# A change to a kernel

A Trainium2 kernel in raw Bass. Each change is traced through the code before it is run; then its result is given, and at the end why.

## The inputs

From the reference program:

~~~python
kernel_name = 'mk_flamingo_gated_d2_seqx_r4_67ae4e'
~~~

The reference program's inputs, by name, type and shape:

~~~text
x: float32 [16, 128, 256]
ctx_1024: float32 [16, 128, 256]
mask_BxS_ik0: int32 [16, 128]
g_xattn: float32 [2]
g_ffn: float32 [2]
L0_xattn_Wq: float32 [256, 256]
L0_xattn_bq: float32 [256]
L0_xattn_Wk: float32 [256, 256]
L0_xattn_bk: float32 [256]
L0_xattn_Wv: float32 [256, 256]
L0_xattn_bv: float32 [256]
L0_xattn_Wo: float32 [256, 256]
L0_xattn_bo: float32 [256]
L0_ffn_Wg: float32 [16, 256]
L0_ffn_W1: float32 [16, 256, 256]
L0_ffn_W2: float32 [16, 128, 256]
L0_ffn_Ws1: float32 [256, 512]
L0_ffn_Ws2: float32 [256, 256]
L1_xattn_Wq: float32 [256, 256]
L1_xattn_bq: float32 [256]
L1_xattn_Wk: float32 [256, 256]
L1_xattn_bk: float32 [256]
L1_xattn_Wv: float32 [256, 256]
L1_xattn_bv: float32 [256]
L1_xattn_Wo: float32 [256, 256]
L1_xattn_bo: float32 [256]
L1_ffn_router_w: float32 [256, 8]
L1_ffn_router_b: float32 [8]
L1_ffn_W1: float32 [8, 256, 1024]
L1_ffn_b1: float32 [8, 1024]
L1_ffn_W2: float32 [8, 1024, 256]
L1_ffn_b2: float32 [8, 256]
~~~

## The kernel

This version passes the check below. Parts that the changes do not touch are left out, as marked.

~~~python
from contextlib import ExitStack
import concourse.bass as bass
from concourse import mybir
F32 = mybir.dt.float32
BF16 = mybir.dt.bfloat16
I32 = mybir.dt.int32
U16 = mybir.dt.uint16
ALU = mybir.AluOpType
ACT = mybir.ActivationFunctionType
AX = mybir.AxisListType
P = 128
T = 16
D = 256
KT = D // P
# ... lines 15 to 20 left out
STAIR = 96 + P
WORK = 11472
# ... lines 23 to 34 left out
TAG = 4
SLAB = (KT * 2 * F0 + D, F1 + (F1 // P // 2) * D)
class Tile:
    def __init__(self, r, off, unroll=2):
        self.r, self.off, self.unroll = r, off, unroll
    def plus(self, k):
        return Tile(self.r, self.off + k, self.unroll)
    @property
    def v(self):
        return self.unroll * self.r + self.off
    @property
    def par(self):
        return self.off % 2
    @property
    def half(self):
        return self.unroll // 2 * self.r + self.off // 2
    @property
    def quarter(self):
        assert self.unroll == 4
        return self.r + self.off // 4
def at(ap, i):
    return ap[:, bass.ds(i, 1), :].rearrange("p a d -> p (a d)")
def need(eng, sem, v):
    if isinstance(v, int) and v <= 0:
        return
    eng.wait_ge(sem, v)
def known(eng, t, offsets):
    if not isinstance(t.v, int):
        for k in offsets:
            eng.lower_val(t.v + k)
def column(ap, first, r, last, width):
    return ap[:, first:first + last + width][:, bass.ds(r, width)]
class Experts:
# ... lines 68 to 71 left out
    def bounded(self, value, scale):
        return self.nc.s_assert_within(value, 0, self.most * scale,
                                       skip_runtime_bounds_check_because="the table holds expert numbers, clamped when it is made")
    def fetch(self, table, j):
        self.eng.reg_load(self.loaded, table[0:1, bass.ds(j.v, 4)])
# ... lines 77 to 80 left out
    def last(self, scale, back=1):
        return self.bounded(self.eng.snap(self.kept[back - 1]), scale)
class Gate:
    def __init__(self, eng, passed):
        self.eng, self.passed, self.count, self.trips = eng, passed, 0, 1
    def __call__(self, *waits):
        for sem, v in waits:
            need(self.eng, sem, v)
        if not all(isinstance(v, int) for _, v in waits):
            self.eng.sem_inc(self.passed, 1)
            self.count += self.trips
    def close(self):
        if self.count:
# ... lines 94 to 100 stand in the diff
        return [(step, half, step) for half in range(2)]
    if step < 8:
        return [(step + step // 7, half, T + step) for half in range(2)]
    return [ALONE[step]] if step in ALONE else []
def inside(t, k):
# ... lines 106 to 117 stand in the diff
def tiles(eng, n, first, last, step, gate=None, unroll=2):
    trips = (n - first - last) // unroll
    assert first + unroll * trips + last == n
    for i in range(first):
        step(Tile(0, i, unroll))
    if gate:
        gate.trips = trips
    if trips:
        with eng.Fori(0, trips) as r:
            for i in range(unroll):
                step(Tile(r, first + i, unroll))
    if gate:
        gate.trips = 1
    for i in range(n - last, n):
        step(Tile(0, i, unroll))
def build(nc, A, out):
    with ExitStack() as ctx:
        def sb(name, shape, dt=F32):
            return ctx.enter_context(nc.sbuf_tensor(name, shape, dt))
        def sem(name):
            return ctx.enter_context(nc.semaphore(name))
        def sem2(name):
            return [sem(f"{name}{i}") for i in range(2)]
# ... lines 141 to 165 left out
        blank = sb("blank", [P, 2 * D + 2 * TAG], BF16)
# ... lines 167 to 183 left out
        work = sb("work", [P, WORK])
        used = [0]
        def part(cols):
            v = work[:, used[0]:used[0] + cols]
            used[0] += cols
# ... lines 189 to 191 left out
        stage = part(SLAB[1])
        shared_cols = used[0]
        kbd = [part(KT * 2 * P).rearrange("p (m a t) -> p m a t", m=KT, a=2) for _ in range(2)]
        probT = [part(GH * P) for _ in range(4)]
        qT = [part(KT * P) for _ in range(2)]
        vpad = [part(H // 2 * VB) for _ in range(2)]
        ctxT = [part(KT * P) for _ in range(2)]
        oT = part(KT * P)
# ... lines 200 to 210 stand in the diff
        used[0] = shared_cols
        rtmp = [part(48 * 16) for _ in range(4)]
        rsmall = part(16 * T)
        used[0] = shared_cols - SLAB[1]
# ... lines 215 to 218 left out
        assert used[0] <= shared_cols
        used[0] = 0
        rows_tagged = [part(2 * (D + TAG)) for _ in range(2)]
# ... lines 222 to 224 left out
        row_tags = [v.rearrange("p (i d) -> p i d", i=2)[:, :, D:D + TAG] for v in rows_tagged]
# ... lines 226 to 232 left out
        assert F0 * 2 == D
# ... lines 234 to 238 left out
        assert used[0] <= WORK
        n = T * SLAB[0]
        both1 = arena[:].rearrange("p (s h f) -> p s h f", s=T, h=2)
        whi = [arena[:, 0:n].rearrange("p (s f) -> p s f", s=T), both1[:, :, 0, :]]
        wlo = [arena[:, n:2 * n].rearrange("p (s f) -> p s f", s=T), both1[:, :, 1, :]]
        o = 2 * T * SLAB[0]
        xT = arena[:, o:o + T * 4 * P].rearrange("p (t c) -> p t c", t=T)
        o += T * 4 * P
        NS = KT * 2 * FS + KT * D
        shi, slo = arena[:, o:o + NS], arena[:, o + NS:o + 2 * NS]
        o += 2 * NS
        sstage = arena[:, o:o + 2 * NS].bitcast(F32)
        o += 2 * NS
        logit = arena[:, o:o + 2 * T * 16].bitcast(F32)
        assert o <= 10 * 2 * SLAB[1]
        o = 6 * 2 * SLAB[1]
        qmask = arena[:, o:o + 2 * T * P].bitcast(I32)
        bias32 = arena[:, o + 2 * T * P:o + 2 * T * P + 8 * D].bitcast(F32)
        o = 7 * 2 * SLAB[1] + SLAB[1]
# ... lines 258 to 270 left out
        xg = [nc.dram_tensor(f"xg{L}", [EXPERTS[L] * REGION + SPARE[L] * P, w], dt, kind="Internal").ap()
              for L, (w, dt) in enumerate(((2 * D, BF16), (D + TAG, I32)))]
        y = nc.dram_tensor("y0", [SLOT_TILES[0] * P, D], F32, kind="Internal").ap()
        const_in = sem("const_in")
        cf_in, cb_in, stairs_in, gate_in, mask_in = sem("cf_in"), sem("cb_in"), sem("stairs_in"), sem("gate_in"), sem("mask_in")
        wat_in = {n: sem("wat_in_" + n) for n in "qkvo"}
        bv_in = sem("bv_in")
        ctx_in, x_in = sem2("ctx_in"), sem2("x_in")
        stage_in = sem2("stage_in")
        sw_in = sem("sw_in")
        zero_set, zero_out = sem("zero_set"), sem("zero_out")
        set_ok, half_set = sem("set_ok"), sem("half_set")
        ones_ok = sem("ones_ok")
        st_ok, mv_ok, ve_ok, rstd_ok, xn_ok, pe_T, xnT_ok = (
            sem2(s) for s in ("st_ok", "mv_ok", "ve_ok", "rstd_ok", "xn_ok", "pe_T", "xnT_ok"))
        pe_k, pe_v, pe_q = sem("pe_k"), sem("pe_v"), sem("pe_q")
        k_ok, v_ok, q_ok = sem("k_ok"), sem("v_ok"), sem("q_ok")
        bias_ok, row_ok, qrow_ok = sem("bias_ok"), sem("row_ok"), sem("qrow_ok")
        pe_s, mx_ok, mh_ok, ml_ok, pe_mt, mt_ok = (sem(s) for s in ("pe_s", "mx_ok", "mh_ok", "ml_ok", "pe_mt", "mt_ok"))
# ... lines 290 to 296 stand in the diff
        picked, both_ok, pe_rank, rank_read, pair_ok = (
            sem(s) for s in ("picked", "both_ok", "pe_rank", "rank_read", "pair_ok"))
        expo_ok, m_ok, slot_ok, tail_ok = (sem(s) for s in ("expo_ok", "m_ok", "slot_ok", "tail_ok"))
        tail_out = sem2("tail_out")
        xthi_ok, xt_ok, index_ok = sem("xthi_ok"), sem("xt_ok"), sem("index_ok")
        scattered = sem2("scattered")
        sh_up, sh_sig, sh_h, sh_hi, sh_lo, sh_dn, sh_x = (
            sem("sh_" + s) for s in ("up", "sig", "h", "hi", "lo", "dn", "x"))
        sws_ok = sem("sws_ok")
        ex = [{s: sem(f"ex{L}_{s}") for s in
               ("rows0", "rows1", "pe_rT", "rT", "up", "upb", "sig", "h", "ha", "hi", "lo", "dn", "y") + (() if L else ("out0", "out1"))}
              for L in range(2)]
        got = sem("got")
        blank_ok, code_ok, less_ok, fade_ok, tag_ok = (sem(s) for s in ("blank_ok", "code_ok", "less_ok", "fade_ok", "tag_ok"))
        tags_read, same_ok, inverse_ok, weight_ok, scaled = (
            sem(s) for s in ("tags_read", "same_ok", "inverse_ok", "weight_ok", "scaled"))
        added = [sem(f"added{i}") for i in range(4)]
        half_ok, cx_ok = sem("half_ok"), sem("cx_ok")
        now_ok = sem("now_ok")
        b2_in = sem("b2_in")
        stored = sem2("stored")
        gate_sem = {e: sem("gate_" + e) for e in ("act", "dve", "pe", "pool", "sp")}
        def fill_tails(eng, L, first, n, done):
            regs = [eng.alloc_register(f"tail{L}_{first}_{i}") for i in range(4)]
            for e in range(first, first + n, 4):
                eng.reg_load(regs, tail[0:1, e:e + 4])
                for r in regs:
                    after = nc.s_assert_within(eng.snap(r), 0, EXPERTS[L] * REGION - P,
                                               skip_runtime_bounds_check_because="a region has P rows more than tokens")
                    eng.dma_start(xg[L][bass.ds(after, P), :], blank[:].bitcast(I32) if L else zeros).then_inc(done, 16)
        block = ctx.enter_context(nc.Block())
        @block.sync
        def _(sp):
            small = [(wr[:].rearrange("p k e -> p (k e)"), A["wr"]), (b1[:], A["b1"]),
                     (rb[:], A["L1_ffn_router_b"].partition_broadcast(P))]
            assert len(small) == SMALL
            def load_x(t):
                sp.dma_start(at(x, t.v), A["x"][bass.ds(t.v, 1)].rearrange("a p d -> (a p) d")).then_inc(x_in[t.par], 16)
            def load_ctx(L, t):
                n = t.plus(T * L)
                need(sp, pe_v, n.v - 1)
                sp.dma_start(ctxT[t.par], A["ctxT"][bass.ds(t.v, 1)].rearrange("a p d -> (a p) d")).then_inc(ctx_in[t.par], 16)
            def load_stage(L, step):
                for tile, half, n in staged(L, step):
# ... lines 341 to 352 stand in the diff
            def store(t):
                need(sp, x_ok, t.v + T + 1)
                sp.dma_start(out[bass.ds(t.v * P, P), :], at(x, t.v)).then_inc(stored[t.par], 16)
            def load_bias(L):
                need(sp, bias_ok, 2 * L)
                sp.dma_start(bias32, A[f"bias{L}"].partition_broadcast(P)).then_inc(bv_in, 16)
            load_x(Tile(0, 0))
            sp.dma_start(cf[:], A["cf"]).then_inc(cf_in, 16)
# ... lines 361 to 363 left out
            sp.dma_start(cb[:].bitcast(U16), A["cb"]).then_inc(cb_in, 16)
            sp.dma_start(stairs.bitcast(U16), A["stairs"]).then_inc(stairs_in, 16)
            load_wat(0, "q")
            sp.dma_start(gates[:], A["gates"].partition_broadcast(P)).then_inc(gate_in, 16)
# ... lines 368 to 374 left out
            for L in range(2):
# ... lines 376 to 381 left out
                def attend(t, L=L):
                    if not isinstance(t.v, int) or t.v + 2 < T:
# ... lines 384 to 389 left out
                    if L == 0 and t.v in AHEAD:
                        load_ahead_stage(t.v)
                    if L == 0 and t.v == 3:
                        sp.dma_start(sstage, A["shared_w"]).then_inc(sw_in, 16)
                    some = SPARE[L] * P // T
                    if isinstance(t.v, int) and t.v == 0:
                        sp.wait_ge(zero_set, 1)
                    if L and isinstance(t.v, int) and t.v == 0:
# ... lines 398 to 400 left out
                    if L and inside(t, -3):
# ... lines 402 to 406 left out
                sp.wait_ge(x_ok, T * (L + 1))
# ... lines 408 to 420 left out
                def row_of(J, i, L=L):
                    r = sp.value_load(tile_row[0:1, bass.ds(2 * J.v + i, 1)])
                    return nc.s_assert_within(r, 0, EXPERTS[L] * REGION + (SPARE[L] - 1) * P,
                                              skip_runtime_bounds_check_because="the table is clamped when it is made")
                def load_rows(J, L=L, s=s, row_of=row_of):
                    if L and not isinstance(J.v, int):
# ... lines 427 to 431 left out
                    for i in range(2):
                        sp.dma_start((rows_in if L else rows0)[J.par][:, i, :], xg[L][bass.ds(row_of(J, i), P), :]).then_inc(s[f"rows{J.par}"], 16)
                def load_ahead(J, L=L, load_rows=load_rows):
                    if not isinstance(J.v, int) or J.v + 2 < SLOT_TILES[L] // 2:
# ... lines 436 to 438 left out
                if L == 0:
                    sp.wait_ge(sh_up, T)
                    load_bias(1)
                    sp.dma_start(qmask, A["qmask"].partition_broadcast(P)).then_inc(mask_in, 16)
                if L:
                    sp.wait_ge(code_ok, 1)
                    sp.dma_start(b2, A["L1_ffn_b2"].rearrange("e d -> (e d)").partition_broadcast(P).rearrange("p (e d) -> p e d", e=8)).then_inc(b2_in, 16)
# ... lines 446 to 449 left out
        def _(pool):
# ... lines 451 to 454 left out
            pool.memset(blank[:, 2 * D:2 * D + 2 * TAG], 0.0).then_inc(half_set, 1)
# ... lines 456 to 459 left out
            def split_lo(L, step):
                for tile, half, n in staged(L, step):
                    c = slab_half(L, half)
                    pool.wait_ge(hi_ok[half], n + 1)
                    if L and tile == 7:
# ... lines 465 to 474 stand in the diff
                pool.tensor_tensor(slo[:, c], sstage[:, c], shi[:, c], ALU.subtract).then_inc(sws_ok, 1)
            def fetch(t):
                gate((got, 32 * t.v), (cx_ok, t.v))
                pool.tensor_copy(slot_now[:].unsqueeze(2), slot[:, :, bass.ds(t.v, 1)]).then_inc(now_ok, 1)
                gate((now_ok, t.v + 1))
                for c in range(2):
                    pool.indirect_dma_start(ygot[c], None, y,
                                            bass.IndirectOffsetOnAxis(ap=slot_now[:, c:c + 1], axis=0)).then_inc(got, 16)
            def low_rows(L, t):
                n = t.plus(T * L)
                gate((xshi_ok, n.v + 1))
                pool.tensor_tensor(xs[t.par][:, D:2 * D], xr, xs[t.par][:, 0:D], ALU.subtract).then_inc(xs_ok, 1)
            def low_turned(t):
                need(pool, xnT_ok[1], t.v + 1)
                gate((xthi_ok, t.v + 1))
                pool.tensor_tensor(at(xT, t.v)[:, KT * P:], xnT[2 + t.par], at(xT, t.v)[:, 0:KT * P], ALU.subtract).then_inc(xt_ok, 1)
            def shared_low(t):
                pool.wait_ge(sh_hi, t.v + 1)
                pool.tensor_tensor(sh_hlo[t.par], sh_hid[t.par], sh_hhi[t.par], ALU.subtract).then_inc(sh_lo, 1)
            def scatter(L, t):
                n = t.plus(T * L)
                gate((xs_ok, n.v + 1), (pair_ok, n.half + 1))
                if L:
                    pool.wait_ge(tag_ok, t.v + 1)
                for c in range(2):
                    pool.indirect_dma_start(xg[L], bass.IndirectOffsetOnAxis(ap=slot_pair[:, c, t.v % 4:t.v % 4 + 1], axis=0),
                                            xs_tagged[t.par].bitcast(I32) if L else xs[t.par][:, 0:2 * D], None).then_inc(scattered[t.par], 16)
            def store_y(J):
                s = ex[0]
                n = min(2, RUN_TILES[0] - 2 * J.v) if isinstance(J.v, int) else 2
# ... lines 505 to 513 left out
            for L in range(2):
                if L:
# ... lines 516 to 520 left out
                    fetch(Tile(0, 0))
                    pool.wait_ge(bias_ok, 4)
                    pool.wait_ge(qrow_ok, 1)
                power(0, Tile(0, T * L))
                if L:
                    fetch(Tile(0, 1))
                power(0, Tile(0, T * L + 1))
# ... lines 528 to 534 stand in the diff
                        if L == 0 and t.v - 1 in AHEAD:
# ... lines 536 to 552 stand in the diff
                    if L == 0:
# ... lines 554 to 566 stand in the diff
            for o in stored:
                pool.wait_ge(o, 16 * T // 2)
            for j in range(RUN_TILES[1]):
                add_rows(j)
            for i, o in enumerate(added):
# ... lines 572 to 574 left out
        def _(act):
            gate = Gate(act, gate_sem["act"])
            def keys(L, t):
# ... lines 578 to 580 left out
                for a in range(2):
                    i = act.activation(kbd[t.par][:, :, a, :], bank[6][:, 0:D].rearrange("p (m t) -> p m t", m=KT), ACT.Copy,
                                       scale=parity[:, a:a + 1])
                i.then_inc(k_ok, 1)
            def values(L, t):
                n = t.plus(T * L)
                need(act, pe_v, n.v + 1)
                if inside(t, 1):
                    need(act, pe_k, n.v + 2)
                need(act, pe_pv, n.v - 1)
                act.activation(vpad[t.par].rearrange("p (n c w) -> p n c w", c=3, w=HD)[:, :, 0:3:2, :],
                               bank[6][:, D:2 * D].rearrange("p (n c w) -> p n c w", c=2, w=HD), ACT.Copy).then_inc(v_ok, 1)
            def queries(t):
                need(act, pe_q, t.v + 1)
                need(act, pe_e, 4 * t.v - 4)
                act.activation(qT[t.par], bank[6][:, 0:D], ACT.Copy, scale=1.0 / 4).then_inc(q_ok, 1)
            def xnT_copy(w, L, t):
# ... lines 598 to 600 left out
                if w == 0 and inside(t, -4):
                    need(act, pe_T[1], n.v - 3)
                if w and L == 0:
                    need(act, xt_ok, t.v - 1)
                    gate((pe_T[1], t.v + 1))
                    act.activation(at(xT, t.v)[:, 0:KT * P], bank[5][:, D:2 * D], ACT.Copy).then_inc(xthi_ok, 1)
# ... lines 607 to 612 stand in the diff
                need(act, xr_ok, n.v + 1)
                act.activation(xs[t.par][:, 0:D], xr, ACT.Copy).then_inc(xshi_ok, 1)
                if L:
                    act.wait_ge(fade_ok, t.half + 1)
                    act.activation(xs_tagged[t.par][:, D:D + TAG], tags[:, t.v, :], ACT.Copy).then_inc(tag_ok, 1)
            def max_copy(L, t):
# ... lines 619 to 621 left out
                act.activation(mT, bank[5][:, D:D + P // 2].bitcast(BF16), ACT.Copy).then_inc(mt_ok, 1)
# ... lines 623 to 634 left out
                        need(act, pe_pv, n.v)
                    act.activation(probT[i], bank[i][:], ACT.Exp).then_inc(exp_ok, 1)
            def shared_gate(t):
                need(act, sh_up, t.v + 1)
# ... lines 639 to 645 stand in the diff
                need(act, sh_h, t.v + 1)
                need(act, sh_dn, t.v - 1)
                act.activation(sh_hhi[t.par], sh_hid[t.par], ACT.Copy).then_inc(sh_hi, 1)
            def shared(pair):
                for q in pair:
                    shared_gate(q)
                for q in pair:
                    shared_high(q)
            def split_hi(L, tile, half, n):
                c = slab_half(L, half)
                act.wait_ge(stage_in[half], 16 * (n + 1))
                if L and tile in (6, 7):
                    act.wait_ge(qrow_ok, 1)
# ... lines 659 to 667 stand in the diff
            for L in range(2):
                act.add_instruction(mybir.InstLoadActFuncSet(name=nc.get_next_instruction_name(), act_func_set_id=LN_EXP, ins=[], outs=[]))
                if L == 0:
                    xnT_copy(0, L, Tile(0, 0))
                keys(L, Tile(0, 0))
                if L:
                    xnT_copy(0, L, Tile(0, 0))
                else:
                    queries(Tile(0, 0))
                def fade(k):
# ... lines 678 to 684 stand in the diff
                        xnT_copy(1, L, t.plus(-3))
                    if t.v == T + 1:
                        xnT_copy(1, L, t.plus(-2))
                    if inside(t, 1):
                        keys(L, t.plus(1))
                    if inside(t, 0):
                        values(L, t)
                    if L == 0 and t.v == T:
# ... lines 693 to 707 stand in the diff
                        queries(t.plus(1))
                    if inside(t, 0):
                        max_copy(L, t)
                        for k in rows:
                            high_rows(L, k)
                        exps(L, t)
                        for i, job in enumerate(staged(L, t.v)):
                            split_hi(L, *job)
                            if t.v == T - 1 and i == 0:
# ... lines 717 to 723 stand in the diff
                if L:
                    act.wait_ge(tail_ok, 2)
                    fill_tails(act, 1, EXPERTS[1] // 2, EXPERTS[1] // 2, tail_out[1])
                if L == 0:
                    for i, pair in enumerate(LEFT):
                        shared(pair)
                        if i == 0:
                            high_rows(L, Tile(0, T - 1))
# ... lines 732 to 737 left out
                def turn(j, s=s, L=L):
                    need(act, s["pe_rT"], j.v + 1)
                    need(act, s["upb" if L else "up"], j.v - 3)
                    act.activation(rowsT[j.off % 4], bank[j.par][:, 0:2 * P].bitcast(BF16), ACT.Copy).then_inc(s["rT"], 1)
                def expert0(j, s=s):
# ... lines 743 to 748 left out
                    if not isinstance(j.v, int) or j.v + 2 < RUN_TILES[0]:
# ... lines 750 to 752 left out
                    act.activation(hid0_hi[q], hid0[q], ACT.Copy).then_inc(s["hi"], 1)
                experts, number = Experts(nc, act, "act_expert", L), []
                def expert1(j, s=s, experts=experts, number=number):
                    if not isinstance(j.v, int) or j.v + 2 < RUN_TILES[1]:
                        turn(j.plus(2))
                    if j.off % 4 == 0:
                        known(act, j, range(-3, 7))
                        experts.fetch(tile_expert, j)
# ... lines 761 to 770 left out
                    act.activation(hid_hi[j.off % 4], hid[j.par], ACT.Copy).then_inc(s["hi"], 1)
# ... lines 772 to 777 left out
        def _(dve):
# ... lines 779 to 802 left out
            def scores(L, t):
# ... lines 804 to 814 left out
                dve.scalar_tensor_tensor(out=to[:, :, GH:2 * GH], in0=rowmax, scalar=-1.0, in1=to[:, :, 0:GH], op0=ALU.mult,
                                         op1=ALU.subtract).then_inc(ml_ok, 1)
# ... lines 817 to 830 left out
            def residual(L, t):
                n = t.plus(T * L)
                need(dve, pe_o, n.v + 1)
                dve.tensor_tensor(at(x, t.v), bank[7][:, 0:D], at(x, t.v), ALU.add).then_inc(x_ok, 1)
            def bias_high(L, half):
# ... lines 836 to 842 left out
                dve.tensor_tensor(bias32[:, c], bias32[:, c], bias3[:, c], ALU.subtract).then_inc(dve_link, 1)
# ... lines 844 to 851 left out
            def combine(t):
                need(dve, got, 32 * (t.v + 1))
                for c, done in enumerate((half_ok, cx_ok)):
                    dve.scalar_tensor_tensor(out=at(x, t.v), in0=ygot[c], scalar=gsel[:, c, bass.ds(t.v, 1)],
                                             in1=at(x, t.v), op0=ALU.mult, op1=ALU.add).then_inc(done, 1)
                    if c == 0:
                        need(dve, half_ok, t.v + 1)
            def logits(L, t):
                n, E = t.plus(T * L), EXPERTS[L]
                pair = chosen(L)[0][:, t.par, :]
                need(dve, pe_lg, n.v + 1)
                if L == 0:
                    dve.tensor_scalar(pair, bank[7][:, D:D + E], 0.0, None, ALU.add)
                    dve.tensor_scalar(at(logit.rearrange("p (t e) -> p t e", t=T), t.v), bank[7][:, D:D + E], 0.0, None,
                                      ALU.add).then_inc(lg_ok, 1)
                else:
                    dve.tensor_tensor(pair, bank[7][:, D:D + E], rb[:], ALU.add).then_inc(lg_ok, 1)
            def choose(L, t, part):
                n, E = t.plus(T * L), EXPERTS[L]
                pair, rest, tmp, ohs, prod, both, m, m3, r = chosen(L)
                oh, at4, rank = ohs[t.v // 2 % 2], t.v % 4, tmp
# ... lines 873 to 875 left out
                if part < 2:
# ... lines 877 to 888 left out
                    else:
                        dve.tensor_tensor(both.rearrange("p (t e) -> p t e", t=2), oh[:, 0], oh[:, 1], ALU.add).then_inc(both_ok, 1)
                        if L:
                            need(dve, fade_ok, t.half)
                            dve.tensor_tensor(less, m[:, 1, :], m[:, 0, :], ALU.subtract).then_inc(less_ok, 1)
# ... lines 894 to 912 left out
            def shared_low(t):
                need(dve, sh_hi, t.v + 1)
                dve.tensor_tensor(sh_hlo[t.par], sh_hid[t.par], sh_hhi[t.par], ALU.subtract).then_inc(sh_lo, 1)
# ... lines 916 to 920 left out
            def shared(pair):
                for q in pair:
                    shared_h(q)
                for q in pair:
                    if q.v >= 2:
                        shared_x(q.plus(-2))
                for q in pair:
                    if q.v < LEFT[0][0].v:
                        shared_low(q)
            for L in range(2):
# ... lines 931 to 973 left out
                def attend(t, L=L, loaded=loaded):
                    def last(k, *parts):
                        for part in parts:
# ... lines 977 to 982 stand in the diff
                        divide(L, t.plus(-1))
                    if L and inside(t, 2):
                        combine(t.plus(2))
                    if inside(t, 2):
                        moments(0, L, t.plus(2), loaded(t.plus(2)))
                    if inside(t, -2) and t.v < T:
# ... lines 989 to 1026 stand in the diff
                    elif t.v == T + 2:
                        last(14, 2, 3)
                        if L == 0:
                            shared(pair_of(6))
# ... lines 1031 to 1036 left out
                link(dve.tensor_tensor(count, taken[:, 0:E], region[:, 0:E], ALU.subtract))
# ... lines 1038 to 1042 left out
                step, a = 1, 0
                while step < E:
                    dve.tensor_copy(ends[1 - a][:, 0:step], ends[a][:, 0:step])
                    link(dve.tensor_tensor(ends[1 - a][:, step:E], ends[a][:, step:E], ends[a][:, 0:E - step], ALU.add))
                    step, a = 2 * step, 1 - a
                if L == 0:
                    shared(LEFT[0])
# ... lines 1050 to 1060 left out
                if L:
                    for k in range(LATE, T):
                        dve.wait_ge(xshi_ok, T + k + 1)
                        dve.tensor_tensor(xs[k % 2][:, D:2 * D], xr, xs[k % 2][:, 0:D], ALU.subtract).then_inc(xs_ok, 1)
# ... lines 1065 to 1068 left out
                def weights_begin(L=L, E=E, small=small):
                    dve.tensor_tensor(small[1], best[:, 1, :], best[:, 0, :], ALU.subtract).then_inc(m_ok, 1)
                    if L == 0:
                        dve.tensor_tensor(rtmp[0][:, 0:T * E].rearrange("p (t e) -> p t e", t=T),
                                          logit.rearrange("p (t e) -> p t e", t=T),
                                          best[:, 0, :].unsqueeze(2).to_broadcast([P, T, E]), ALU.subtract).then_inc(m_ok, 1)
# ... lines 1075 to 1089 left out
                def slots_end(L=L, skip=before_row(3)):
                    link(dve.tensor_reduce(rtmp[0][:, 640:640 + 2 * T], skip, AX.X, ALU.add))
                    dve.tensor_tensor(slot[:].rearrange("p c t -> p (c t)"), row[:].rearrange("p c t -> p (c t)"), rtmp[0][:, 640:640 + 2 * T],
                                      ALU.subtract).then_inc(index_ok, 1)
# ... lines 1094 to 1121 left out
                def weigh(j, s=s):
                    which, code, fade = (row_tags[j.off // 2 % 2][:, :, k] for k in range(3))
# ... lines 1124 to 1128 left out
                    dve.tensor_scalar(inv, fade, 1.0, None, ALU.add).then_inc(inverse_ok, 1)
                    need(dve, same_ok, j.half + 1)
                    dve.tensor_tensor(weight[:, c], same, fade, ALU.max).then_inc(tags_read, 1)
# ... lines 1132 to 1136 left out
                def expert0(j, s=s, result=result):
# ... lines 1138 to 1147 left out
                    dve.tensor_tensor(hid0_lo[q], hid0[q], hid0_hi[q], ALU.subtract).then_inc(s["lo"], 1)
                def expert1(j, s=s, result=result, experts=experts, number=number):
# ... lines 1150 to 1169 left out
                    dve.tensor_tensor(hid_lo[j.off % 4], hid[j.par], hid_hi[j.off % 4], ALU.subtract).then_inc(s["lo"], 1)
# ... lines 1171 to 1184 left out
        def _(pe):
# ... lines 1186 to 1222 left out
            def hide(turned, last):
                for b in range(4):
                    for i in range(4):
                        first = turned * STAIR + 96 - 32 * b
# ... lines 1227 to 1285 left out
            def bank7_read(L, residuals, routed, ranked):
                need(pe, x_ok, T * L + residuals)
                need(pe, lg_ok, T * L + routed)
                need(pe, rank_read, T // 2 * L + ranked)
# ... lines 1290 to 1295 left out
            def rank(L, t):
                n, E = t.plus(T * L), EXPERTS[L]
                both = chosen(L)[5]
                need(pe, both_ok, n.half + 1)
                ranks, totals = bank[7][:, D + 32:D + 32 + 2 * E], bank[7][:, D + 96:D + 96 + E]
                pe.matmul(ranks, earlier, both, start=True, stop=False, skip_group_check=True)
                pe.matmul(ranks[:, E:2 * E], onesb, both[:, 0:E], start=False, stop=True, skip_group_check=True)
                pe.matmul(totals, onesb, both[:, 0:E], start=True, stop=False, skip_group_check=True)
                i = pe.matmul(totals, onesb, both[:, E:2 * E], start=False, stop=True, skip_group_check=True)
                i.then_inc(pe_rank, 1)
            def route(L, t):
                n, E, e0 = t.plus(T * L), EXPERTS[L], 16 * L
                need(pe, xnT_ok[1], n.v + 1)
                for k in range(KT):
                    i = pe.matmul(bank[7][:, D:D + E], xnT[2 + t.par][:, k * P:(k + 1) * P], wr[:, k, e0:e0 + E],
                                  start=(k == 0), stop=(k == KT - 1))
                i.then_inc(pe_lg, 1)
# ... lines 1313 to 1317 left out
            w2h, w2l = (w[:, KT * 2 * FS:].rearrange("p (k f) -> p k f", k=KT) for w in (shi, slo))
            def shared_down(t):
                need(pe, sh_lo, t.v + 1)
                need(pe, sh_x, t.v - 1)
                for k in range(KT):
                    f = slice(k * P, (k + 1) * P)
                    for q, (a, b) in enumerate(((sh_hhi, w2h), (sh_hlo, w2h), (sh_hhi, w2l))):
# ... lines 1325 to 1327 left out
            def shared_up(t):
                if t.v == 0:
                    pe.wait_ge(sws_ok, 3)
# ... lines 1331 to 1334 left out
                for m in range(4):
                    for k in range(KT):
                        hi, lo = xt[:, k * P:(k + 1) * P], xt[:, (KT + k) * P:(KT + k + 1) * P]
                        f = slice(m * P, (m + 1) * P)
                        for q, (w, v) in enumerate(((w1h, hi), (w1h, lo), (w1l, hi))):
# ... lines 1340 to 1342 left out
            def shared(t):
                shared_up(t)
                if t.v >= 2:
                    shared_down(t.plus(-2))
            pe.wait_ge(zero_set, 1)
            for L in range(2):
# ... lines 1349 to 1372 left out
                def attend(t, L=L):
                    v = t.v
                    if inside(t, 0):
                        score(L, t)
                    if inside(t, -1) and v < T:
# ... lines 1378 to 1383 stand in the diff
                        less_max(L, t)
                    if inside(t, 1):
                        proj_v(L, t.plus(1))
                    if L == 0 and v == T:
# ... lines 1388 to 1394 stand in the diff
                        need(pe, mt_ok, t.plus(T * L).v + 1)
                        turn_x(0, L, t.plus(2))
                    if inside(t, -2):
                        need(pe, mt_ok, min(v + 1, T) + T * L)
                        if v >= T:
                            need(pe, xnT_ok[1], v - 2 + T * L)
# ... lines 1401 to 1414 stand in the diff
                                shared(q)
# ... lines 1416 to 1426 stand in the diff
                    elif v == T + 2:
                        if L == 0:
                            shared(Tile(0, 6))
                        bank7_read(L, T, 16, 7)
                        rank(L, Tile(0, 14))
                        if L == 0:
                            shared(Tile(0, 7))
                tiles(pe, T + LAG, T + LAG, 0, attend)
                if L == 0:
                    for pair in LEFT:
                        for q in pair:
                            shared(q)
                    for q in LEFT[-1]:
# ... lines 1440 to 1445 left out
                def turn_rows(j, s=s, rows=rows1 if L else rows0):
                    J = j.off % 4 // 2
                    need(pe, s[f"rows{J}"], 32 * (j.quarter + 1))
                    need(pe, s["rT"], j.v - 1)
                    to = bank[j.par][:, 0:2 * P].bitcast(BF16)
                    for c in range(4):
                        i = pe.transpose(to[:, c * P:(c + 1) * P], rows[J][:, j.par, c * P:(c + 1) * P], identb)
                    i.then_inc(s["pe_rT"], 1)
                slabs = SLAB[L] * (1 + 3 * L)
                most = (EXPERTS[L] - 1) * slabs
                apart = SLAB[1] if L else T * SLAB[0]
                w_hi, w_lo = arena[:, 0:65536 - SLAB[1]], arena[:, apart:65536]
                def up(e, j, L, m, k, to):
                    c = m * P + k * (2 * SLAB[1] if L else 2 * F0)
                    hi, lo = (rowsT[j.off % 4][:, i * P:(i + 1) * P] for i in (k, KT + k))
                    for q, (w, v) in enumerate(((w_hi, hi), (w_hi, lo), (w_lo, hi))):
# ... lines 1462 to 1464 left out
                def aim_up(e, L, m, k):
                    c = m * P + k * (2 * SLAB[1] if L else 2 * F0)
                    for w in (w_hi, w_lo):
                        pe.lower_ap(column(w, c, e, most, P), for_matmul_weights=True)
                def aim_down(e, k, L=L):
                    c = k // 4 * 2 * SLAB[1] + F1 + (k % 4) * D if L else KT * 2 * F0
                    for w in (w_hi, w_lo):
                        pe.lower_ap(column(w, c, e, most, D))
                def down(e, j, k, L=L):
# ... lines 1474 to 1476 left out
                    else:
                        nk, c = F1 // P, k // 4 * 2 * SLAB[1] + F1 + (k % 4) * D
                        a_hi, a_lo = (v[j.off % 4][:, k * P:(k + 1) * P] for v in (hid_hi, hid_lo))
                    for q, (a, w) in enumerate(((a_hi, w_hi), (a_lo, w_hi), (a_hi, w_lo))):
# ... lines 1481 to 1569 left out
    for L in range(2):
# ... lines 1571 to 1574 left out
    for L in range(2):
# ... lines 1576 to 1611 left out
~~~

## The check

Each version is built for the chip and then run in the instruction-level simulator with its race detector on. The run must end, and the outputs must be finite and agree with the reference within bounds. A version can fail by a data race, a semaphore race, a deadlock, NaN or inf, wrong values, a read of memory that it has not written, or a refusal by the build. The simulator fills memory that was never written with NaN and refuses most reads of bytes that still belong to an earlier tile.

## Change 1, to the kernel above

~~~diff
--- before.py
+++ after.py
@@ -94,7 +94,9 @@
             self.eng.wait_ge(self.passed, self.count)
 def slab_half(L, half):
     return slice(half * SLAB[L] // 2, (half + 1) * SLAB[L] // 2)
-AHEAD = {step: (10 + k // 2, k % 2, k) for k, step in enumerate((0, 1, 2, 3, 4, 8, 9, 10, 11, 12, 13, 14))}
+AHEAD = {}
+for k in range(12):
+    AHEAD.setdefault(k // 2 if k < 10 else k - 3, []).append((10 + k // 2, k % 2, k % 2 if k < 10 else 0, k // 2 if k < 11 else 6))
 ALONE = {9: (9, 0, T + 8), 11: (9, 1, T + 8), 13: (7, 0, T + 9), 15: (7, 1, T + 9)}
 def staged(L, step):
     if L == 0:
@@ -106,12 +108,13 @@
     return not isinstance(t.v, int) or 0 <= t.v + k < T
 def step_is(t, *steps):
     return isinstance(t.v, int) and t.v in steps
-LATE = 13
-ROWS_LAST = {16: (9, 10), 17: (11, 12), 18: (13, 14, 15)}
-def rows_at(t):
-    if t.v in ROWS_LAST:
-        return [Tile(0, k) for k in ROWS_LAST[t.v]]
-    return [t.plus(-7)] if inside(t, -7) else []
+LATE = 14
+MADE_LAST = {16: (10, 11), 17: (12, 13), 18: (14, 15)}
+SENT_LAST = {16: (9, 10), 17: (11, 12), 18: (13, 14, 15)}
+def rows_made(t):
+    return [Tile(0, k) for k in MADE_LAST[t.v]] if t.v in MADE_LAST else [t.plus(-6)] if t.v >= 6 else []
+def rows_sent(t):
+    return [Tile(0, k) for k in SENT_LAST[t.v]] if t.v in SENT_LAST else [t.plus(-7)] if t.v >= 7 else []
 def pair_of(q):
     return [Tile(0, q), Tile(0, q + 1)]
 LEFT = [[Tile(0, q), Tile(0, q + 1)] for q in range(8, T, 2)]
@@ -200,11 +203,15 @@
         rsum = part(D)
         rowmax = bank[0][:, 0:H].rearrange("p (i c) -> p i c", i=4)
         mT, mrow = (part(P // 2).bitcast(BF16) for _ in range(2))
+        first = used[0]
+        aside = [stage[:, slab_half(1, 1)], work[:, first:first + SLAB[1] // 2]]
         ygot = [part(D) for _ in range(2)]
         xr = part(D)
         xs_tagged = [part(D + TAG) for _ in range(2)]
         xs = [v.bitcast(BF16) for v in xs_tagged]
+        assert used[0] >= first + SLAB[1] // 2
         tags = part(T * TAG).rearrange("p (t k) -> p t k", t=T)
+        assert T * TAG == 64
         less = part(2)
         stairs = part(STAIR).bitcast(BF16)
         assert used[0] <= WORK
@@ -290,7 +297,7 @@
         pe_e, exp_ok, pe_pv = sem("pe_e"), sem("exp_ok"), sem("pe_pv")
         ln_ok, rs_ok, o_ok, pe_o, x_ok = (sem(s) for s in ("ln_ok", "rs_ok", "o_ok", "pe_o", "x_ok"))
         hi_ok, lo_ok = sem2("hi_ok"), sem2("lo_ok")
-        ahead_in, ahead_hi, ahead_lo = sem("ahead_in"), sem("ahead_hi"), sem("ahead_lo")
+        ahead_in, ahead_hi, ahead_lo = sem2("ahead_in"), sem2("ahead_hi"), sem2("ahead_lo")
         pe_lg, lg_ok, kept_ok, xr_ok, xshi_ok, xs_ok = (
             sem(s) for s in ("pe_lg", "lg_ok", "kept_ok", "xr_ok", "xshi_ok", "xs_ok"))
         dve_link = sem("dve_link")
@@ -341,12 +348,13 @@
                     c = slab_half(L, half)
                     need(sp, lo_ok[half], n)
                     if L:
-                        sp.wait_ge(ahead_lo, len(AHEAD))
+                        for place, done in enumerate(ahead_lo):
+                            sp.wait_ge(done, 7 - 2 * place)
                     sp.dma_start(stage[:, c], A[f"slab{L}"][tile][:, c]).then_inc(stage_in[half], 16)
             def load_ahead_stage(step):
-                tile, half, k = AHEAD[step]
-                need(sp, ahead_lo, k)
-                sp.dma_start(stage[:, slab_half(1, 1)], A["slab1"][tile][:, slab_half(1, half)]).then_inc(ahead_in, 16)
+                for tile, half, place, k in AHEAD[step]:
+                    need(sp, ahead_lo[place], k)
+                    sp.dma_start(aside[place], A["slab1"][tile][:, slab_half(1, half)]).then_inc(ahead_in[place], 16)
             def load_wat(L, n):
                 i = "qkvo".index(n)
                 sp.dma_start(wat[:, i].rearrange("p k d -> p (k d)"), A[f"wat{L}"][i]).then_inc(wat_in[n], 16)
@@ -465,10 +473,10 @@
                         pool.wait_ge(q_ok, T + T // 2 * (half + 1))
                     pool.tensor_tensor(wlo[L][:, tile, c], stage[:, c], whi[L][:, tile, c], ALU.subtract).then_inc(lo_ok[half], 1)
             def split_ahead(step):
-                tile, half, k = AHEAD[step]
-                c = slab_half(1, half)
-                pool.wait_ge(ahead_hi, k + 1)
-                pool.tensor_tensor(wlo[1][:, tile, c], stage[:, slab_half(1, 1)], whi[1][:, tile, c], ALU.subtract).then_inc(ahead_lo, 1)
+                for tile, half, place, k in AHEAD[step]:
+                    c = slab_half(1, half)
+                    pool.wait_ge(ahead_hi[place], k + 1)
+                    pool.tensor_tensor(wlo[1][:, tile, c], aside[place], whi[1][:, tile, c], ALU.subtract).then_inc(ahead_lo[place], 1)
             def split_shared(half):
                 c = slice(half * NS // 2, (half + 1) * NS // 2)
                 pool.wait_ge(sws_ok, 1)
@@ -528,7 +536,7 @@
                 if L:
                     fetch(Tile(0, 2))
                 def attend(t, L=L):
-                    rows = rows_at(t)
+                    made, sent = rows_made(t), rows_sent(t)
                     if inside(t, -1) and t.v < T:
                         pool.wait_ge(pe_s, 4 * (T * L + t.v) + 1)
                         split_lo(L, t.v - 1)
@@ -536,17 +544,20 @@
                             split_ahead(t.v - 1)
                         if L == 0 and t.v in (6, 7):
                             split_shared(t.v - 6)
+                    if t.v < T:
+                        for k in sent:
+                            scatter(L, k)
+                    if L and inside(t, 3):
+                        fetch(t.plus(3))
                     if inside(t, 2):
                         power(0, t.plus(T * L + 2))
                     if inside(t, -2) and t.v < T:
                         power(1, t.plus(T * L - 2))
                     if t.v == T:
                         power(1, t.plus(T * L - 1))
-                    for k in rows[:1]:
-                        if not (L and k.v >= LATE):
+                    if t.v < T:
+                        for k in made:
                             low_rows(L, k)
-                    if L and inside(t, 3):
-                        fetch(t.plus(3))
                     if t.v == T - 1:
                         power(1, t.plus(T * L - 1))
                         split_lo(L, t.v)
@@ -554,13 +565,16 @@
                         for k in {T: (13, 14), T + 1: (15,)}.get(t.v, (t.v - 3,)):
                             if 0 <= k < T:
                                 low_turned(Tile(0, k))
-                    for i, k in enumerate(rows):
-                        if i and not (L and k.v >= LATE):
-                            low_rows(L, k)
-                        scatter(L, k)
-                        if L == 0 and t.v == T + 2:
-                            for q in LEFT[i] + (LEFT[i + 1] if i == 2 else []):
-                                shared_low(q)
+                    if t.v >= T:
+                        for i, k in enumerate(sent):
+                            if k.v >= made[0].v and not (L and k.v >= LATE):
+                                low_rows(L, k)
+                            scatter(L, k)
+                            if L == 0 and t.v == T + 2:
+                                for q in LEFT[i] + (LEFT[i + 1] if i == 2 else []):
+                                    shared_low(q)
+                        if sent[-1].v < made[-1].v and not (L and made[-1].v >= LATE):
+                            low_rows(L, made[-1])
                 tiles(pool, T + LAG, T + LAG, 0, attend, gate)
                 if L == 0:
                     tiles(pool, SLOT_TILES[0] // 2, 2, 2, store_y)
@@ -607,6 +621,8 @@
                 act.activation(xnT[2 * w + t.par], bank[5][:, w * D:(w + 1) * D], ACT.Copy).then_inc(xnT_ok[w], 1)
             def high_rows(L, t):
                 n = t.plus(T * L)
+                if n.v == 0:
+                    act.wait_ge(ahead_lo[1], 5)
                 gate((kept_ok, 2 * n.v + 2), (xs_ok, n.v), (scattered[t.par], 32 * n.half))
                 act.activation(xr, at(x, t.v), ACT.Identity, scale=kept_rstd[:, bass.ds(t.v, 1)],
                                bias=kept_shift[:, bass.ds(t.v, 1)]).then_inc(xr_ok, 1)
@@ -639,7 +655,8 @@
                 if t.v == 0:
                     for done in lo_ok:
                         act.wait_ge(done, T)
-                    act.wait_ge(ahead_lo, len(AHEAD))
+                    for place, done in enumerate(ahead_lo):
+                        act.wait_ge(done, 7 - 2 * place)
                 need(act, sh_h, t.v - 1)
                 act.activation(sh_act[t.par], bank[t.par][:, 2 * P:4 * P], ACT.Silu).then_inc(sh_sig, 1)
             def shared_high(t):
@@ -659,9 +676,9 @@
                     act.wait_ge(bias_ok, 4)
                 act.activation(whi[L][:, tile, c], stage[:, c], ACT.Copy).then_inc(hi_ok[half], 1)
             def split_ahead(step):
-                tile, half, k = AHEAD[step]
-                act.wait_ge(ahead_in, 16 * (k + 1))
-                act.activation(whi[1][:, tile, slab_half(1, half)], stage[:, slab_half(1, 1)], ACT.Copy).then_inc(ahead_hi, 1)
+                for tile, half, place, k in AHEAD[step]:
+                    act.wait_ge(ahead_in[place], 16 * (k + 1))
+                    act.activation(whi[1][:, tile, slab_half(1, half)], aside[place], ACT.Copy).then_inc(ahead_hi[place], 1)
             act.wait_ge(gate_in, 16)
             act.activation(tgate[:], gates[:], ACT.Tanh).then_inc(set_ok, 1)
             act.wait_ge(cf_in, 16)
@@ -678,7 +695,7 @@
                     need(act, less_ok, k // 2 + 1)
                     act.activation(tags[:, k:k + 2, 2], less, ACT.Exp).then_inc(fade_ok, 1)
                 def attend(t, L=L):
-                    rows = rows_at(t)
+                    rows = rows_made(t)
                     if inside(t, 1):
                         xnT_copy(0, L, t.plus(1))
                     if inside(t, -3) and t.v < T + 1:
@@ -693,15 +710,16 @@
                         shared(pair_of(0))
                     if t.v == T:
                         xnT_copy(1, L, t.plus(-2))
-                    if L and t.v >= 7 and (t.v % 2 or t.v >= T):
-                        fade({T: 10, T + 1: 12, T + 2: 14}.get(t.v, t.v - 7))
-                    last = 0 if t.v < T else len(rows) if L else 1
-                    for k in rows[:last]:
-                        high_rows(L, k)
+                    if L and t.v >= 6 and (t.v % 2 == 0 or t.v >= T):
+                        fade({T: 10, T + 1: 12, T + 2: 14}.get(t.v, t.v - 6))
+                    if L and t.v >= T:
+                        for k in rows:
+                            high_rows(L, k)
                     if L == 0 and t.v >= T:
+                        high_rows(L, rows[0])
                         shared(pair_of(2 * (t.v - T) + 2))
-                        for k in rows[1:2]:
-                            high_rows(L, k)
+                        if rows[1].v < T - 1:
+                            high_rows(L, rows[1])
                     if inside(t, -1) and t.v < T:
                         inverse_sums(L, t.plus(-1))
                     if L == 0 and inside(t, 1):
@@ -717,7 +735,7 @@
                                 inverse_sums(L, t)
                         if L == 0 and t.v in AHEAD:
                             split_ahead(t.v)
-                    if L == 0 and isinstance(t.v, int) and t.v == 5:
+                    if L == 0 and t.v == 5:
                         act.wait_ge(sw_in, 16)
                         act.activation(shi, sstage, ACT.Copy).then_inc(sws_ok, 1)
                 tiles(act, T + LAG, T + LAG, 0, attend, gate)
@@ -977,6 +995,10 @@
                             choose(L, Tile(0, k), part)
                     if inside(t, 0):
                         scores(L, t)
+                    if t.v <= T and inside(t, -3):
+                        logits(L, t.plus(-3))
+                    if t.v % 2 == 0 and 6 <= t.v <= T:
+                        last(t.v - 6, 2)
                     if L and inside(t, 1):
                         queries(t.plus(1))
                     if inside(t, -1) and t.v < T:
@@ -989,38 +1011,32 @@
                         moments(1, L, t.plus(-2), (x_ok, t.v + T * L - 1))
                     if inside(t, 2):
                         normalise(0, L, t.plus(2))
+                    if inside(t, -1):
+                        residual(L, t.plus(-1))
                     if inside(t, -2) and t.v < T:
                         normalise(1, L, t.plus(-2))
-                    if inside(t, -1):
-                        residual(L, t.plus(-1))
                     if step_is(t, T - 1, T):
                         moments(1, L, t.plus(-1), (x_ok, t.v + T * L))
                     if L == 0 and t.v == T:
                         shared(pair_of(0))
-                    if t.v < T:
-                        if t.v % 2 and t.v >= 5:
-                            last(t.v - 5, 0)
-                        if t.v % 2 == 0 and t.v >= 6:
-                            last(t.v - 6, 1)
+                    if t.v % 2 == 0 and 6 <= t.v <= T:
+                        last(t.v - 6, 3)
+                    if t.v % 2 == 0 and 4 <= t.v <= T:
+                        last(t.v - 4, 0)
+                    if t.v % 2 and 5 <= t.v < T:
+                        last(t.v - 5, 1)
                     if step_is(t, T - 1, T):
                         normalise(1, L, t.plus(-1))
                     if t.v == T - 1:
                         divide(L, t)
-                    if t.v <= T and inside(t, -3):
-                        logits(L, t.plus(-3))
-                    if t.v < T and t.v % 2 and t.v >= 7:
-                        last(t.v - 7, 2, 3)
-                    if t.v == T - 1:
-                        last(10, 1)
-                    elif t.v == T:
-                        last(10, 2, 3)
-                        last(12, 0, 1)
+                    if t.v == T:
+                        last(12, 1)
                         if L == 0:
                             shared(pair_of(2))
                         logits(L, t.plus(-2))
                     elif t.v == T + 1:
+                        logits(L, t.plus(-2))
                         last(12, 2, 3)
-                        logits(L, t.plus(-2))
                         if L == 0:
                             shared(pair_of(4))
                         last(14, 0, 1)
@@ -1378,6 +1394,11 @@
                         weigh_v(L, t.plus(-1))
                     if inside(t, 1):
                         proj_q(L, t.plus(1))
+                    if v <= T and inside(t, -3):
+                        bank7_read(L, v - 1, v - 3, max(0, (v - 5) // 2))
+                        if v % 2 == 0 and v >= 6:
+                            rank(L, t.plus(-6))
+                        route(L, t.plus(-3))
                     if inside(t, 0):
                         turn_max(L, t)
                         score_turned(L, t)
@@ -1388,7 +1409,7 @@
                         for q in pair_of(0):
                             shared(q)
                     if inside(t, -1):
-                        bank7_read(L, v - 1, max(0, v - 3), max(0, (v - 6) // 2))
+                        bank7_read(L, v - 1, max(0, v - 2), max(0, (v - 4) // 2))
                         proj_o(L, t.plus(-1))
                     if inside(t, 2):
                         proj_k(L, t.plus(2))
@@ -1401,14 +1422,6 @@
                         turn_x(1, L, t.plus(-2))
                     if v == T - 1:
                         weigh_v(L, t)
-                    if inside(t, -1):
-                        need(pe, x_ok, v + T * L)
-                    if v % 2 and 7 <= v < T:
-                        rank(L, t.plus(-7))
-                    if v == T:
-                        rank(L, Tile(0, 10))
-                    if v <= T and inside(t, -3):
-                        route(L, t.plus(-3))
                     if v == T:
                         if L == 0:
                             for q in pair_of(2):
@@ -1416,11 +1429,10 @@
                         bank7_read(L, T, 14, 6)
                         route(L, t.plus(-2))
                     elif v == T + 1:
+                        if L == 0:
+                            shared(Tile(0, 4))
                         bank7_read(L, T, 15, 6)
                         rank(L, Tile(0, 12))
-                        if L == 0:
-                            shared(Tile(0, 4))
-                        bank7_read(L, T, 15, 7)
                         route(L, t.plus(-2))
                         if L == 0:
                             shared(Tile(0, 5))
~~~

### Trace

Step 1, hunks in order.
- `AHEAD`: 12 slab halves keyed by steps 0-4 (two each), 7 and 8, with a place and a per-place count.
- `rows_made`, `rows_sent`, `LATE = 14` replace `rows_at`.
- `aside[1]` aliases `work` over `ygot`, `xr` and part of `xs_tagged[0]`.
- `ahead_in/hi/lo` become pairs; the SP, Pool and Act users follow.
- Pool `attend`: scatter and fetch move first, low rows follow.
- Act: `high_rows` waits on `ahead_lo[1]`; fade and rows come one step earlier.
- DVE: logits and part 2 go early, residual precedes normalise, parts 0, 1 and 3 are shifted.
- PE: rank and route precede `turn_max`; bank 7 wait counts change; two waits are removed.

Step 2, counts. Place 0 receives k=0,2,4,6,8,10,11 with counts 0,1,2,3,4,5,6. Place 1 receives k=1,3,5,7,9 with counts 0 to 4. The finals are 7 and 5, which equals `7 - 2 * place`. Tiles 10 to 15, both halves, appear once each. Each semaphore has one chain: load, hi, lo, next load behind `need(sp, ahead_lo[place], k)`, so no two DMAs share a count in flight.

Step 3, space. `arena` viewed as 16 x 2 x f over 65536 gives SLAB[1]=2048, so half a slab is 1024 fp32 columns. `ygot`+`xr`+`xs_tagged` = 512+256+520 = 1288 columns, so the assert holds. `aside[1]` ends 256 columns into `xs_tagged[0]`. `WORK` does not grow; T*TAG = 64. Place 0 is stage columns 1024:2048, while layer 0's own slabs use only 0:768.

Step 4, can `xr` be overwritten while `aside[1]` is live? The first writer is `high_rows(0)` at Act t=6, behind `act.wait_ge(ahead_lo[1], 5)`. The fifth increment is Pool's read of k=9, at Pool t=5, after the DMA and Act's read. Pool t=5 waits for nothing from Act t=6. `xs` writes follow `xr_ok`. `ygot` is filled only by layer 1's `fetch`. Closed by that wait.

Step 5, does SP stall? SP step 1 needs `ahead_lo[0] >= 1`, from Pool t=1, behind `pe_s >= 5`; the old step 1 had the same need. Step 7 needs 5 (k=8, Pool t=5). Step 8 needs 6 (k=10, Pool t=8). The old table had the same one-step distance at step 9.

Step 6, Pool rows.
- t=6 makes row 0; t=7 sends row 0 and makes row 1; t=15 sends 8 and makes 9.
- t=16 sends 9, makes 10, sends 10, makes 11. t=17 sends 11, makes 12, sends 12, makes 13.
- t=18, layer 0: sends 13, makes and sends 14, then 15. Layer 1 leaves 14 and 15 to DVE's `range(LATE, T)`.

Every row is made once. Act makes 10, 11 / 12, 13 / 14, with 15 after the loop in layer 0; layer 1 makes both at t=18. `high_rows(11)` needs `xs_ok >= 11` (low 10) and `scattered[1] >= 160` (rows 1,3,5,7,9); Pool t=16 supplies both without row 11. `high_rows(13)` needs low 12 and scatter 11, and is met likewise. For layer 1, row 15 waits for DVE's row 14 and scatter 13, which Pool t=18 issues first. DVE increments `xs_ok` only after `xshi_ok >= T+15`, itself behind `xs_ok >= T+14`, so the two increment sources are ordered.

Step 7, DVE parts. Pair 0: logits 0 at t=3, logits 1 and part 0 at t=4, part 1 at t=5, parts 2 and 3 at t=6, then part 0 of pair 2. Logits 2 overwrites half the pair buffer before part 1, as formerly, where part 1 ran at t=6 after logits 2. Logits 3 now comes after part 1, as before. Tail: t=16 runs logits 13, 2(10), 3(10), 0(12), 1(12), logits 14; t=17 runs logits 15, 2(12), 3(12), 0(14), 1(14). No pair is overwritten before part 0. Waits inside `choose` are largely left out.

Step 8, bank 7. Before rank/route at v the previous writes are proj_o(v-2), route(v-4) and earlier ranks. The call waits for residuals v-1, logits v-3, ranks (v-5)//2: v=6 gives 0, v=7 gives 1, v=9 gives 2, v=16 gives 5; ranks issued number the same. Before proj_o: logits v-2, ranks (v-4)//2, so v=6 gives 1 and v=16 gives 6, again exact. The removed `need(pe, x_ok, ...)` is replaced by the next `bank7_read`.

Step 9, the removed `bank7_read(L, T, 15, 7)`: could route(15) write bank 7 while DVE reads rank 12? The Trainium skill says PE write and DVE read in one bank and quadrant collide. DVE now does `logits(L, t.plus(-2))` before `last(12, 2, 3)`. Logits waits for `pe_lg`, raised by route(15)'s last matmul, and matmuls complete in program order, so the rank read comes after route. In the steady loop the order is also rank, route, then logits and part 2. The start flag of route clears bits, not the finished rank data.

Step 10, cycle around proj_o. At v=6 it needs logits 3 and `rank_read >= 1`; DVE t=6 does logits 3 and part 2 before residual 5. The line raising `rank_read` is left out; the name and split fit part 2. Logits 3 needs route 3, hence Act's xnT copy of tile 3, which comes second in Act t=6, before `max_copy` needs `turn_max`. Residual 5 ahead of normalise(1,4): proj_o precedes `turn_x(1, 4)` on PE, so no cycle.

Step 11, layer 1 fade. Part 1(k) at t=k+5 needs fade(k-2), at Act t=k+4; fade(k) at k+6 needs part 1(k). Tail: part 1(12) at DVE t=16 needs fade(10) at Act t=16, which needs only part 1(10) from t=15 and Act's xnT copy of 14, supplied by PE v=16 without part 1(12). Row 10 then finds `fade_ok` at 6.

Step 12, the moved fetch. `fetch(t+3)` needs `cx_ok >= t+3` from combine(t+2) at DVE t, which comes before DVE needs power(0, t+2). scatter(t-7) needs part 3 from DVE t-1 or earlier. No loop forms.

Step 13, layer 0 tail. PE `shared(4)` now precedes rank 12. It needs DVE's low(2), which DVE t=16 issues in `shared(pair_of(2))`, fed by Act after `high_rows(10)`, itself satisfied by Pool t=15. DVE's t=17 logits come before `shared(pair_of(4))`, and PE reaches route(15) without it.

Step 14, weighing. No fault was found in the printed lines. The riskiest new access is the DMA into `aside[1]` over `xr` and `xs_tagged[0]`, closed by `act.wait_ge(ahead_lo[1], 5)`. The residual risk is the unseen body of `choose`. The forecast is a pass.

Verdict before the run: it passes the check (chance of passing: 78 in 100).

### Result

The version passed the check.

## Why change 1 passed

A near version deadlocked:

~~~text
DeadlockException: Deadlock detected!
simulate(): machine quiescent with 13 timeline(s) still parked — deadlock:
  Core 0: PL waits for an instruction of its own.
  The program has branches, so an instruction said to be still to come may never run.
  Core 0: PL is stuck at I-917 (TensorTensor, kernel.py:483): sws_ok (Sem200) is 0 and must be >= 1. PL I-917 (TensorTensor, kernel.py:483) would add 1, but PL is stuck at it; 1 more instruction would add to it.
[cut]
~~~

From that version to this one (the hunks that bear on the fault; 5 others are left out):

~~~diff
--- before.py
+++ after.py
@@ -736,4 +736,7 @@
                         if L == 0 and t.v in AHEAD:
                             split_ahead(t.v)
+                    if L == 0 and t.v == 5:
+                        act.wait_ge(sw_in, 16)
+                        act.activation(shi, sstage, ACT.Copy).then_inc(sws_ok, 1)
                 tiles(act, T + LAG, T + LAG, 0, attend, gate)
                 if L:
~~~

The code decides this case: a wait needs an increment that can run before it. The place the near run shows to be fragile is `sws_ok`. Pool's `split_shared` runs at t=6 and t=7 of layer 0. Each call first does `pool.wait_ge(sws_ok, 1)`, and on Pool only the subtract behind that wait adds to the semaphore.

The first increment must therefore come from Act: `act.activation(shi, sstage, ACT.Copy).then_inc(sws_ok, 1)` at t=5, behind `sw_in`, which SP's load at t=3 raises. Pool then adds two, and PE's `pe.wait_ge(sws_ok, 3)` is met.

Change 1 only shortens the guard to `if L == 0 and t.v == 5:`. `tiles(act, T + LAG, T + LAG, 0, attend, gate)` unrolls every step, so `t.v` is always an int and the block is still emitted once.

The near version has no such block. Its message fits exactly: `sws_ok` is 0, PL is stuck at I-917, which would itself add 1, and one more instruction would add to it, likely Pool's other half. Both remaining increments lie at or behind the blocked wait.

The other fragile place is the alias of `aside[1]` with `xr` and `xs_tagged[0]`. Place 1 has five uses, all loaded by step 4, and `act.wait_ge(ahead_lo[1], 5)` precedes the first write of `xr`. Removing that wait was not run.

The trace in hindsight. The forecast was right. Steps 2 and 4 closed the riskiest new access: five uses of place 1, ended before `high_rows(0)`. Steps 8 to 10 closed the bank 7 counts and order. Step 1 left out the edited guard of the `shi` copy, and no later step traced who first raises `sws_ok`, which is what the near version lacked. Steps 7, 9, 10 and 11 leaned on the left-out body of `choose`; step 10 said that the line raising `rank_read` was unseen. The pass settles those doubts for the simulator run, not for the chip.

To carry over. When a change rewrites the block around a semaphore whose waiting engine increments it only behind its own first wait, confirm that one increment from another engine is still emitted and can run before the first wait.
